# Masked self-attention, cross-attention and a top-2 expert feed-forward layer

A Trainium2 kernel in raw Bass, and a series of changes to it. Each change is traced through the code, then its result is given.

The kernel handles two batches per step over four steps. A prologue, a runtime loop and an epilogue are walked by every engine with its own handlers, and inside the loop the self-attention of step `it + 1` runs beside the cross-attention of step `it`. PE fills PSUM banks, and ScalarE and VectorE empty them, the `work` banks under the counts `work_full` and `work_free`. Queries and keys are split into three bfloat16 parts, the first written by ScalarE and the other two by VectorE for q and by Pool for k; SP stores the parts to DRAM and reloads them as stacked rows, ordered by `split`, `stored` and `stacked`. After the walk, tokens are scattered to expert slots by indirect DMA, the experts run in pairs, and the results are gathered, summed and normalised. `link` makes VectorE or Pool wait for its own last instruction where one operation depends on the one before.

## The inputs

The reference program's inputs, by name, type and shape:

~~~text
x: float32 [8, 256, 256]
ctx_1024: float32 [8, 256, 256]
L0_attn_Wqkv: float32 [768, 256]
L0_attn_bqkv: float32 [768]
L0_attn_Wo: float32 [256, 256]
L0_attn_bo: float32 [256]
L0_xattn_Wq: float32 [256, 256]
L0_xattn_bq: float32 [256]
L0_xattn_Wk: float32 [256, 256]
L0_xattn_bk: float32 [256]
L0_xattn_Wv: float32 [256, 256]
L0_xattn_bv: float32 [256]
L0_xattn_gamma: float32 [256]
L0_xattn_beta: float32 [256]
L0_ffn_w_router: float32 [256, 8]
L0_ffn_wi: float32 [8, 256, 1024]
L0_ffn_wo: float32 [8, 1024, 256]
~~~

## The kernel

This version passes the check below. Parts that the changes do not touch are left out, as marked.

~~~python
from contextlib import ExitStack
import concourse.bass as bass
from concourse import mybir
F32 = mybir.dt.float32
BF16 = mybir.dt.bfloat16
U32 = mybir.dt.uint32
ALU = mybir.AluOpType
ACT = mybir.ActivationFunctionType
AX = mybir.AxisListType.X
P = 128
B, T, D = 8, 256, 256
H, HD, WIN = 16, 16, 64
C = D // P
STEP_B = 2
ST = STEP_B * T
STEPS = B // STEP_B
TT = ST // P
QT = T // P
NT = B * QT
G = H // 4
Q_SLOTS = (0, 1, 0, 1, 2, 0)
K_SLOTS = (0, 0, 1, 1, 0, 2)
KR = 6 * HD
MR = 3
KEYS0 = {"s": 192, "c": 256}
E, TOPK, CAP, F = 8, 2, 160, 1024
GROUPS = 2
GT = NT // GROUPS
SLOTS = GROUPS * CAP
FC = F // P
FULL = SLOTS // P
REST = SLOTS - FULL * P
BAD = 4096.0
NEG = -3.0e38
EPS = 1e-5
PROLOGUE = (
# ... lines 37 to 42 left out
LOOP = (
# ... lines 44 to 53 left out
EPILOGUE = (
# ... lines 55 to 60 left out
WORK_JOBS = {"SF": 8, "CK": 4, "CV": 2, "CQ": 4, "M": 1, "Y1s": 2, "Y1c": 3, "Y2": 1, "Y3": 1, "R": 2, "W": 9}
WB = 2
W_LOADS = 10
def jobs_of(seg):
    return WORK_JOBS[seg[0] + seg[1] if seg[0] == "Y1" else seg[0]]
XB = 6
PAIR_JOBS = [(kind, i, n) for i in range(2) for kind, count in (("h", FC), ("y", FULL + 1)) for n in range(count)]
PER_BANK = [len(PAIR_JOBS[b::XB]) for b in range(XB)]
def expert_turn(job, it):
    kind, i, n = job
    if kind == "x":
        return XB + n, it * 2 + i
    n = PAIR_JOBS.index(job)
    return n % XB, it * PER_BANK[n % XB] + n // XB
# ... lines 75 to 89 left out
    def at(self, phase, seg, j):
        name, it = phase
        b, n = self.local[(name, seg, j)]
        if name == "loop":
            return b, it * self.total["loop"][b] + self.total["pro"][b] + n
        if name == "epi":
            return b, (STEPS - 1) * self.total["loop"][b] + self.total["pro"][b] + n
        return b, n
def wait(eng, sem, value):
    if not isinstance(value, int) or value > 0:
        eng.wait_ge(sem, value)
def attention_and_experts(nc: bass.Bass, a, out):
    turns = WorkTurns()
    with ExitStack() as ctx:
        def sb(name, shape, dt=F32):
            return ctx.enter_context(nc.sbuf_tensor(name, shape, dt))
        def sem(name):
            return ctx.enter_context(nc.semaphore(name))
        work = [ctx.enter_context(nc.psum_tensor(f"work{i}", [P, 512], F32)) for i in range(WB)]
        nat = [ctx.enter_context(nc.psum_tensor(f"nat{i}", [P, 512], F32)) for i in range(2)]
        byk = [ctx.enter_context(nc.psum_tensor(f"byk{i}", [P, 512], F32)) for i in range(2)]
        pv = ctx.enter_context(nc.psum_tensor("pv", [P, 512], F32))
        spare = ctx.enter_context(nc.psum_tensor("spare", [P, 512], F32))
# ... lines 113 to 139 left out
        ARENA_U = H * ST // 2
# ... lines 141 to 167 left out
        NM = GROUPS * E * TOPK * GT
# ... lines 169 to 184 left out
        WI, WO, HT_, XE, XET = C * F, FC * D, FC * SLOTS, (FULL + 1) * D, C * SLOTS
# ... lines 186 to 192 left out
        YE = FULL * D + P
# ... lines 194 to 196 left out
        part_dram = {k: nc.dram_tensor(f"part_{k}", [D, 3, ST], BF16).ap() for k in ("sq", "sk", "cq", "ck")}
        m_dram = nc.dram_tensor("m_rows", [MR, H, T], BF16).ap()
        x_dram = nc.dram_tensor("expert_x", [E * SLOTS, D], F32).ap()
        y_dram = nc.dram_tensor("expert_y", [E * SLOTS + 1, D], F32).ap()
# ... lines 201 to 221 left out
        stacked = {k: sem(f"stacked_{k}") for k in ("sq", "sk", "cq", "ck")}
        v_ready = sem("v_ready")
        mp_ready = sem("mp_ready")
        m_stored = sem("m_stored"); m_rows = sem("m_rows")
        exp_ready = sem("exp_ready")
        x1_ready = sem("x1_ready"); x2_ready = sem("x2_ready")
        x2_saved = sem("x2_saved")
        var_ready = sem("var_ready"); rstd_ready = sem("rstd_ready"); lnv_ready = sem("lnv_ready")
        dve_seq = sem("dve_seq"); pool_seq = sem("pool_seq")
        done = sem("done")
        def unit(step, layer, b):
            return step * 4 + (b if layer == "s" else 2 + b)
        def norms_before(step, layer, b):
            return step * 6 + (b if layer == "s" else 2 + 2 * b)
        def walk(handlers, fori):
            def run(plan, phase, s_step, c_step):
                for seg in plan:
                    f = handlers.get(seg[0])
                    if f is not None:
                        step = c_step if len(seg) > 1 and seg[1] == "c" else s_step
                        f(phase, seg, step, *seg[1:])
            run(PROLOGUE, ("pro", 0), 0, 0)
            with fori(0, STEPS - 1) as it:
                if "begin" in handlers:
                    handlers["begin"]()
                run(LOOP, ("loop", it), it + 1, it)
            if "begin" in handlers:
                handlers["begin"]()
            run(EPILOGUE, ("epi", 0), STEPS, STEPS - 1)
        def emptied(eng, phase, seg, *jobs):
            for j in jobs:
                b, n = turns.at(phase, seg, j)
                eng.wait_ge(work_free[b], n + 1)
        banks8 = [*work, *nat, *byk, pv, spare]
        def experts(eng, pair):
            with eng.Fori(0, E // 2 - 1) as it:
                pair(it, False)
            pair(E // 2 - 1, True)
        def ex_result(eng, job, it):
            b, n = expert_turn(job, it)
            eng.wait_ge(ex_free[b], n + 1)
        block = ctx.enter_context(nc.Block())
        @block.sync
        def _(sp):
# ... lines 266 to 275 left out
            for dst, src in ((bv["s"], a["L0_attn_bqkv"][2 * D:3 * D]), (bv["c"], a["L0_xattn_bv"]), (bo, a["L0_attn_bo"]),
                             (gamma, a["L0_xattn_gamma"]), (beta, a["L0_xattn_beta"])):
                sp.dma_start(dst[:, :], src.partition_broadcast(P)).then_inc(w_in, 16)
            for i in range(1, STEPS):
                sp.dma_start(xres[:, i * TT:(i + 1) * TT, :], x_v[:, i * TT:(i + 1) * TT, :]).then_inc(x_in, 16)
            for n in "qkv":
                sp.dma_start(wc[n][:, :, :], a[f"L0_xattn_W{n}"].rearrange("(c p) n -> p c n", p=P)).then_inc(w_in2, 16)
            sp.dma_start(wr[:, :, :], a["L0_ffn_w_router"].rearrange("(c p) e -> p c e", p=P)).then_inc(w_in2, 16)
            sp.wait_ge(zeros_ready, 1)
            sp.dma_start(x_dram.rearrange("(n p) d -> p n d", p=P),
                         zeros[:, :].unsqueeze(1).broadcast_to([P, E * SLOTS // P, D])).then_inc(cleared, 16)
            sp.dma_start(y_dram[E * SLOTS:E * SLOTS + 1, :], zeros[0:1, :]).then_inc(cleared, 16)
            ctx_v = a["ctx_1024"].rearrange("b (t p) d -> p (b t) d", p=P)
            part_v = {k: v.rearrange("(h r) s t -> r s h t", r=HD) for k, v in part_dram.items()}
            def held(*values):
                for v in values:
                    if not isinstance(v, int):
                        sp.compute_val(v)
                return values
            def stack_side(layer, side, step, waits):
                key = layer + side
                n_before = step * 2 + (0 if layer == "s" else 1)
                was_loaded, is_split, is_stored = held(step * (6 * 16), (n_before + 1) * C, (n_before + 1) * 16)
                waits = [(s, held(v)[0]) for s, v in waits]
                sp.wait_ge(split[side], is_split)
                wait(sp, stacked[key], was_loaded)
                sp.dma_start(part_dram[key].rearrange("(c p) s t -> p c s t", p=P), parts[side][:, :, :, :])\
                    .then_inc(stored[side], 16)
                for s, v in waits:
                    wait(sp, s, v)
                sp.wait_ge(stored[side], is_stored)
                slots = Q_SLOTS if side == "q" else K_SLOTS
                for i, part in enumerate(slots):
                    sp.dma_start(stack[key][i * HD:(i + 1) * HD, :, :], part_v[key][:, part, :, :])\
                        .then_inc(stacked[key], 16)
            def unit_used(layer, step):
                return [(pv_full, (unit(step, layer, 1) - 4 + 1) * G)]
            def SF(ph, seg, step):
                sp.dma_start(ctxin[:, :, :], ctx_v[:, bass.ds(step * TT, TT), :]).then_inc(ctx_in, 16)
                stack_side("s", "q", step, unit_used("s", step))
                if isinstance(step, int):
                    emptied(sp, ph, ("W",), 6, 7)
                stack_side("s", "k", step, [])
            def CQ(ph, seg, step):
                stack_side("c", "k", step, unit_used("c", step))
                stack_side("c", "q", step, [])
            def M(ph, seg, step, layer, b):
                were_loaded, are_stored = held(unit(step, layer, b) * 16, unit(step, layer, b) * 16 + 16)
                emptied(sp, ph, seg, 0)
                wait(sp, m_rows, were_loaded)
                sp.dma_start(m_dram.rearrange("m h t -> (m h) t"), mT[:, :]).then_inc(m_stored, 16)
                sp.wait_ge(m_stored, are_stored)
                sp.dma_start(stack[layer + "q"][KR:KR + MR, :, b * T:(b + 1) * T], m_dram).then_inc(m_rows, 16)
            walk({"SF": SF, "CQ": CQ, "M": M}, sp.Fori)
            sp.wait_ge(pv_full, 2 * B * G)
            wi_v = a["L0_ffn_wi"].rearrange("e (c p) f -> p e c f", p=P)
            wo_v = a["L0_ffn_wo"].rearrange("e (c p) d -> p e c d", p=P)
            def load_weights(e, i):
                sp.dma_start(wi[i], wi_v[:, bass.ds(e, 1), :, :].rearrange("p e c f -> p (e c) f")).then_inc(wi_in[i], 16)
                sp.dma_start(wo[i], wo_v[:, bass.ds(e, 1), :, :].rearrange("p e c f -> p (e c) f")).then_inc(wo_in[i], 16)
            def load_tokens(e, i):
                sp.dma_start(xe[i][:, 0:FULL, :], x_dram[bass.ds(e * SLOTS, FULL * P), :].rearrange("(t p) d -> p t d", p=P))\
                    .then_inc(xe_in[i], 16)
                sp.dma_start(xe[i][0:REST, FULL, :], x_dram[bass.ds(e * SLOTS + FULL * P, REST), :]).then_inc(xe_in[i], 16)
            for i in range(2):
                load_weights(i, i)
            sp.wait_ge(put_done, NT * TOPK * 16)
            for i in range(2):
                load_tokens(i, i)
            def pair(it, last):
                for i in range(2):
                    e = it * 2 + i
                    for n in range(FULL + 1):
                        ex_result(sp, ("y", i, n), it)
                    sp.dma_start(y_dram[bass.ds(e * SLOTS, FULL * P), :].rearrange("(t p) d -> p t d", p=P),
                                 ye[i][:, 0:FULL * D].rearrange("p (t d) -> p t d", t=FULL)).then_inc(y_stored[i], 16)
                    for n in range(2):
                        sp.dma_start(y_dram[bass.ds(e * SLOTS + FULL * P, REST), n * P:(n + 1) * P],
                                     ye[i][n * REST:(n + 1) * REST, FULL * D:YE]).then_inc(y_stored[i], 16)
                    if not last:
                        load_weights(e + 2, i)
# ... lines 357 to 365 left out
        def _(pe):
            def work_job(phase, seg, j, emit):
                b, n = turns.at(phase, seg, j)
                wait(pe, work_free[b], n)
                emit(work[b]).then_inc(work_full[b], 1)
            def transposes(bank, srcs):
                for i, src in enumerate(srcs):
                    last = nc.tensor.transpose(bank[:, i * P:(i + 1) * P], src, ident[:, :])
                return last
            def by_feature(bank, w, m):
                for c in range(C):
                    last = nc.tensor.matmul(bank[:, :], w[:, c, m * P:(m + 1) * P], xT[:, c, :], start=(c == 0), stop=(c == C - 1))
                return last
            def by_token(bank, w, t0):
                for t in range(2):
                    for c in range(C):
                        last = nc.tensor.matmul(bank[:, t * D:(t + 1) * D], xT[:, c, (t0 + t) * P:(t0 + t + 1) * P], w[:, c, :],
                                                start=(c == 0), stop=(c == C - 1))
                return last
            def chunks_in(phase, seg, src):
                for c in range(C):
                    work_job(phase, seg, c, lambda bank: transposes(bank, [src[:, t, c * P:(c + 1) * P] for t in range(TT)]))
            pe.wait_ge(consts, 1)
            pe.wait_ge(w_in, 16 * W_LOADS)
            for m in range(8):
# ... lines 391 to 408 left out
            def CK(ph, seg, step):
                pe.wait_ge(ctx_in, (step + 1) * 16)
                if isinstance(step, int):
                    pe.wait_ge(w_in2, 16 * 4)
                chunks_in(ph, seg, ctxin)
                emptied(pe, ph, seg, 0, 1)
                for m in range(C):
                    work_job(ph, seg, C + m, lambda bank: by_feature(bank, wc["k"], m))
            def CV(ph, seg, step):
                for n in range(2):
                    work_job(ph, seg, n, lambda bank: by_token(bank, wc["v"], 2 * n))
            def CQ(ph, seg, step):
                pe.wait_ge(x1_ready, (step + 1) * STEP_B)
                chunks_in(ph, seg, x1)
                emptied(pe, ph, seg, 0, 1)
                for m in range(C):
                    work_job(ph, seg, C + m, lambda bank: by_feature(bank, wc["q"], m))
            def bank_scores(bank, full, mask, pairs):
                n = mask.shape[1] * mask.shape[2]
                nc.tensor.matmul(bank[:, 0:n], identb[:, :], mask[:, :, :].rearrange("p a b -> p (a b)"), start=True, stop=False)
                w = mask.shape[2]
                for i, (lhsT, rhs) in enumerate(pairs):
                    last = nc.tensor.matmul(bank[:, i * w:(i + 1) * w], lhsT, rhs, start=False, stop=(i == len(pairs) - 1))
                last.then_inc(full, 1)
            def N(ph, seg, step, layer, b, g):
# ... lines 434 to 437 left out
                U = unit(step, layer, b)
# ... lines 439 to 447 left out
            def M(ph, seg, step, layer, b):
                pe.wait_ge(mp_ready, unit(step, layer, b) + 1)
                def rows(bank):
                    o = bank[:, :].bitcast(BF16)
                    for t in range(QT):
                        last = nc.tensor.transpose(o[:, t * P:(t + 1) * P], mp[:, t, :], identb[:, :])
                    return last
                work_job(ph, seg, 0, rows)
# ... lines 456 to 470 left out
            def T_(ph, seg, step, layer, b, g):
                q, k = stack[layer + "q"], stack[layer + "k"]
                U = unit(step, layer, b)
# ... lines 474 to 489 left out
            def Y1(ph, seg, step, layer, b):
                U = unit(step, layer, b)
                pe.wait_ge(yT_ready, (U + 1) * G)
                for t in range(QT):
                    work_job(ph, seg, t, lambda bank: transposes(bank, [yT[:, g, t * P:(t + 1) * P] for g in range(G)]))
                if layer == "c":
                    work_job(ph, seg, QT, lambda bank: transposes(
                        bank, [fq["c"][:, c, b * T + t * P:b * T + (t + 1) * P] for t in range(QT) for c in range(C)]))
            def Y2(ph, seg, step, layer, b):
                emptied(pe, ph, ("Y1", "s", b), 0, 1)
                work_job(ph, seg, 0, lambda bank: transposes(
                    bank, [ynat[:, t, c * P:(c + 1) * P] for c in range(C) for t in range(QT)]))
            def Y3(ph, seg, step, layer, b):
                emptied(pe, ph, ("Y2", "s", b), 0)
                def project(bank):
                    for t in range(QT):
                        for c in range(C):
                            last = nc.tensor.matmul(bank[:, t * D:(t + 1) * D], ynT[:, c, t * P:(t + 1) * P], woT[:, c, :],
                                                    start=(c == 0), stop=(c == C - 1))
                    return last
                work_job(ph, seg, 0, project)
            def R(ph, seg, step, layer, b):
                pe.wait_ge(x2_ready, step * STEP_B + b + 1)
                work_job(ph, seg, 0, lambda bank: transposes(
                    bank, [x2[:, t, c * P:(c + 1) * P] for c in range(C) for t in range(QT)]))
                emptied(pe, ph, seg, 0)
                def router(bank):
                    for t in range(QT):
                        for c in range(C):
                            last = nc.tensor.matmul(bank[:, t * 8:(t + 1) * 8], x2T[:, c, t * P:(t + 1) * P], wr[:, c, :],
                                                    start=(c == 0), stop=(c == C - 1))
                    return last
                work_job(ph, seg, 1, router)
            pe.wait_ge(consts, 2)
            walk({"SF": SF, "CK": CK, "CV": CV, "CQ": CQ, "N": N, "M": M, "T": T_, "Y1": Y1, "Y2": Y2, "Y3": Y3, "R": R}, pe.Fori)
            pe.wait_ge(choice_ready, 1)
            pe.wait_ge(consts, 2)
            nc.tensor.matmul(spare[:, 0:NM], tri[:, :], choice[:, :], start=True, stop=True)
            nc.tensor.matmul(spare[:, NM:2 * NM], onesb[:, :], choice[:, :], start=False, stop=True, skip_group_check=True)\
# ... lines 529 to 532 left out
            pe.wait_ge(routed, 1)
            def ex_job(job, it, emit):
                b, n = expert_turn(job, it)
                wait(pe, ex_free[b], n)
                emit(banks8[b]).then_inc(ex_full[b], 1)
            def tokens_T(i, it):
                pe.wait_ge(xe_in[i], it * 32 + 32)
                for c in range(C):
                    def emit(bank):
                        for t in range(FULL + 1):
                            n = P if t < FULL else REST
                            mm = nc.tensor.transpose(bank[:, t * P:t * P + n], xe[i][0:n, t, c * P:(c + 1) * P], ident[0:n, 0:n])
                        return mm
                    ex_job(("x", i, c), it, emit)
            def hidden(i, it):
                pe.wait_ge(wi_in[i], it * 16 + 16)
                for f in range(FC):
                    def emit(bank):
                        for c in range(C):
                            mm = nc.tensor.matmul(bank[:, 0:SLOTS], wi[i][:, c, f * P:(f + 1) * P], xeT[i][:, c, :],
                                                  start=(c == 0), stop=(c == C - 1))
                        return mm
                    ex_job(("h", i, f), it, emit)
            def output(i, it):
# ... lines 557 to 559 left out
                for t in range(FULL):
                    def emit(bank):
                        for f in range(FC):
                            mm = nc.tensor.matmul(bank[:, 0:D], hT[i][:, f, t * P:(t + 1) * P], wo[i][:, f, :],
                                                  start=(f == 0), stop=(f == FC - 1))
                        return mm
                    ex_job(("y", i, t), it, emit)
                def rest(bank):
                    for f in range(FC):
                        for n in range(2):
                            mm = nc.tensor.matmul(bank[n * REST:(n + 1) * REST, 0:P], hT[i][:, f, FULL * P:SLOTS],
                                                  wo[i][:, f, n * P:(n + 1) * P], start=(f == 0), stop=(f == FC - 1),
                                                  skip_group_check=True)
                    return mm
                ex_job(("y", i, FULL), it, rest)
            def pair(it, last):
                for i in range(2):
                    for c in range(C):
                        ex_result(pe, ("x", i, c), it)
                    hidden(i, it)
                    if not (last and i == 1):
                        tokens_T(1 - i, it + i)
                    output(i, it)
# ... lines 583 to 585 left out
        def _(act):
            nc.scalar.preload_act_table_set("natural_log_exp_and_others")
            def take(phase, seg, j, emit):
                b, n = turns.at(phase, seg, j)
                act.wait_ge(work_full[b], n + 1)
                return emit(work[b]).then_inc(work_free[b], 1)
            def copy_out(phase, seg, j, dst, cols=512):
                take(phase, seg, j, lambda bank: nc.scalar.activation(dst, bank[:, 0:cols] if dst.ndim == 2 else
                     bank[:, 0:cols].rearrange("p (a b) -> p a b", a=dst.shape[1]), ACT.Copy))
            def xT_out(ph, seg):
                for c in range(C):
                    copy_out(ph, seg, c, xT[:, c, :])
            def f_out(phase, seg, j, dst, part, func, bias, scale):
                def emit(bank):
                    nc.scalar.activation(dst, bank[:, :], func, bias=bias, scale=scale)
                    return nc.scalar.activation(part, bank[:, :], func, bias=bias, scale=scale)
                take(phase, seg, j, emit)
            for m in range(8):
                dst = wqkvT[:, :, m * P:(m + 1) * P] if m < 6 else woT[:, :, (m - 6) * P:(m - 5) * P]
                copy_out(("pro", 0), ("W",), m, dst, cols=2 * P)
            def q_step(step, layer):
                return step * 2 + (0 if layer == "s" else 1)
            def SF(ph, seg, step):
                xT_out(ph, seg)
                if isinstance(step, int):
                    emptied(act, ph, ("W",), 8)
                    act.wait_ge(consts, 2)
                wait(act, stored["q"], q_step(step, "s") * 16)
                for m in range(C):
                    f_out(ph, seg, C + m, fq["s"][:, m, :], parts["q"][:, m, 0, :], ACT.Identity, bias[:, 0, m:m + 1], 0.25)
                wait(act, stored["k"], q_step(step, "s") * 16)
                for m in range(C):
                    f_out(ph, seg, 2 * C + m, fk[:, m, :], parts["k"][:, m, 0, :], ACT.Identity, bias[:, 0, C + m:C + m + 1], 1.0)
            def CK(ph, seg, step):
                xT_out(ph, seg)
                act.wait_ge(stored["k"], q_step(step, "c") * 16)
                for m in range(C):
                    f_out(ph, seg, C + m, fk[:, m, :], parts["k"][:, m, 0, :], ACT.Relu, bias[:, 1, C + m:C + m + 1], 1.0)
            def CQ(ph, seg, step):
                xT_out(ph, seg)
                act.wait_ge(stored["q"], q_step(step, "c") * 16)
                for m in range(C):
                    f_out(ph, seg, C + m, fq["c"][:, m, :], parts["q"][:, m, 0, :], ACT.Relu, bias[:, 1, m:m + 1], 0.25)
            def M(ph, seg, step, layer, b):
                U = unit(step, layer, b)
                wait(act, m_stored, U * 16)
                take(ph, seg, 0, lambda bank: nc.scalar.activation(mT[:, :], bank[0:MR * H, :].bitcast(BF16)[:, 0:T], ACT.Copy))
            def yT_out(U, g):
                act.wait_ge(pv_full, U * G + g + 1)
                nc.scalar.activation(yT[:, g, :], pv[:, 0:T], ACT.Copy).then_inc(yT_ready, 1)
            def T_(ph, seg, step, layer, b, g):
                U = unit(step, layer, b)
                n0 = KEYS0[layer]
                wait(act, pv_full, U * G + g - 1)
                for i in range(3):
                    job = 3 * g + i
                    act.wait_ge(byk_full[job % 2], U * 6 + job // 2 + 1)
                    if i < 2:
                        dst, src = probs[:, g % 2, 2 * i:2 * i + 2, 0:n0], byk[job % 2][:, 0:2 * n0].rearrange("p (a b) -> p a b", a=2)
                    else:
                        dst, src = probs[:, g % 2, :, 256:384], byk[job % 2][:, :].rearrange("p (a b) -> p a b", a=4)
                    nc.scalar.activation(dst, src, ACT.Exp).then_inc(exp_ready, 1)
                if g > 0:
                    yT_out(U, g - 1)
                if g == G - 1:
                    yT_out(U, g)
            def rstd_of(number):
                act.wait_ge(var_ready, number + 1)
                nc.scalar.activation(lnv[:, :], mv[:, :, 1], ACT.Ln, bias=eps[:, :]).then_inc(lnv_ready, 1)
                act.wait_ge(lnv_ready, number + 1)
                nc.scalar.activation(rstd[:, :], lnv[:, :], ACT.Exp, scale=-0.5).then_inc(rstd_ready, 1)
            def Y1(ph, seg, step, layer, b):
                if layer == "c":
                    for i in range(2):
                        rstd_of(norms_before(step, layer, b) + i)
            def Y3(ph, seg, step, layer, b):
                rstd_of(norms_before(step, layer, b))
            def Y2(ph, seg, step, layer, b):
                copy_out(ph, seg, 0, ynT[:, :, :])
            def R(ph, seg, step, layer, b):
                copy_out(ph, seg, 0, x2T[:, :, :])
            walk({"SF": SF, "CK": CK, "CQ": CQ, "M": M, "T": T_, "Y1": Y1, "Y2": Y2, "Y3": Y3, "R": R}, act.Fori)
            act.wait_ge(diff_ready, 1)
            nc.scalar.activation(expd[:, :, :], diff[:, :, :], ACT.Exp).then_inc(expd_ready, 1)
            def ex_take(job, it, emit):
                b, n = expert_turn(job, it)
                act.wait_ge(ex_full[b], n + 1)
                emit(banks8[b]).then_inc(ex_free[b], 1)
            def tokens_T(i, it):
                if i == 0 and isinstance(it, int) and it == 0:
                    act.wait_ge(routed, 1)
                for c in range(C):
                    ex_take(("x", i, c), it, lambda bank: nc.scalar.activation(xeT[i][:, c, :], bank[:, 0:SLOTS], ACT.Copy))
            def pair(it, last):
                for i in range(2):
                    for f in range(0, FC, 2):
                        ex_take(("h", i, f), it, lambda bank: nc.scalar.activation(hT[i][:, f, :], bank[:, 0:SLOTS], ACT.Relu))
                    if not (last and i == 1):
                        tokens_T(1 - i, it + i)
                    wait(act, y_stored[i], it * 48)
                    ex_take(("y", i, 1), it, lambda bank: nc.scalar.activation(ye[i][:, D:2 * D], bank[:, 0:D], ACT.Copy))
            tokens_T(0, 0)
# ... lines 688 to 691 left out
        def _(dve):
            V = nc.vector
            seq = [0]
            def link(ins):
                seq[0] += 1
                ins.then_inc(dve_seq, 1)
                dve.wait_ge(dve_seq, seq[0])
            def begin():
                seq[0] = 0
                dve.sem_clear(dve_seq)
            def split23(dst, f, rest, last_sem, before):
                wait(dve, last_sem, before)
                link(V.tensor_tensor(rest, f, dst[0], ALU.subtract))
                link(V.tensor_copy(dst[1], rest))
                V.tensor_tensor(dst[2], rest, dst[1], ALU.subtract).then_inc(last_sem, 1)
            bk, n = turns.at(("pro", 0), ("W",), 8)
            dve.wait_ge(work_full[bk], n + 1)
            by_col = work[bk][:, 0:4 * C].rearrange("p (l m) -> p l m", l=2)
            V.tensor_scalar(bias[:, :, 0:C], by_col[:, :, 0:C], 0.25, None, ALU.mult)
            V.tensor_copy(bias[:, :, C:2 * C], by_col[:, :, C:2 * C]).then_inc(work_free[bk], 1)
            dve.wait_ge(w_in, 16 * W_LOADS)
            def q_split(ph, seg, layer, n_before):
                for m in range(C):
                    emptied(dve, ph, seg, C + m)
                    split23([parts["q"][:, m, i, :] for i in range(3)], fq[layer][:, m, :], resq[:, :], split["q"],
                            n_before * C + m)
            def v_out(ph, seg, j0, layer, step):
                wait(dve, pv_full, (unit(step, layer, 1) - 4 + 1) * G)
                for n in range(2):
                    b, cnt = turns.at(ph, seg, j0 + n)
                    dve.wait_ge(work_full[b], cnt + 1)
                    v = vone[layer][:, 2 * n:2 * n + 2, :, 0:HD]
                    bvb = bv[layer][:, :].unsqueeze(1).broadcast_to([P, 2, D]).rearrange("p t (h d) -> p t h d", h=H)
                    src = work[b][:, :].rearrange("p (t h d) -> p t h d", t=2, h=H)
                    if layer == "s":
                        V.tensor_tensor(v, src, bvb, ALU.add).then_inc(work_free[b], 1)
                    else:
                        V.tensor_tensor(v, src, bvb, ALU.add).then_inc(work_free[b], 1)
                        emptied(dve, ph, seg, j0 + n)
                        V.tensor_scalar(v, v, 0.0, None, ALU.max).then_inc(v_ready, 1)
            def SF(ph, seg, step):
                q_split(ph, seg, "s", step * 2)
                v_out(ph, seg, 3 * C, "s", step)
            def CV(ph, seg, step):
                v_out(ph, seg, 0, "c", step)
            def CQ(ph, seg, step):
                q_split(ph, seg, "c", step * 2 + 1)
            def N(ph, seg, step, layer, b, g):
                U = unit(step, layer, b)
                for i in range(3):
# ... lines 742 to 746 left out
                    else:
                        w = mq1[layer].shape[2]
                        dst = negm[:, 1, 4 * g + 2 * i - 2:4 * g + 2 * i]
                        src = bank[:, 0:2 * w].rearrange("p (h k) -> p h k", h=2)
                    V.tensor_reduce(dst, src, AX, ALU.max, negate=True).then_inc(nat_free[job % 2], 1)
                if g == G - 1:
                    for n in range(2):
                        dve.wait_ge(nat_free[n], (U + 1) * 6)
                    wait(dve, m_stored, U * 16)
                    link(V.tensor_copy(mp[:, :, 0:H], negm[:, :, :]))
                    split23([mp[:, :, i * H:(i + 1) * H] for i in range(3)], negm[:, :, :], rm[:, :, :], mp_ready, U)
            def norm(number, dst_of, last):
                for t in range(QT):
                    i = V.bn_stats(stats[:, t, :], r[:, t, :])
                link(i)
                for t in range(QT):
                    i = V.bn_aggr(mv[:, t, :], stats[:, t, :])
                i.then_inc(var_ready, 1)
                dve.wait_ge(rstd_ready, number + 1)
                link(V.tensor_tensor(newton[:, :], rstd[:, :], rstd[:, :], ALU.mult))
                link(V.scalar_tensor_tensor(out=newton[:, :], in0=mv[:, :, 1], scalar=EPS, in1=newton[:, :], op0=ALU.add, op1=ALU.mult))
                link(V.tensor_scalar(newton[:, :], newton[:, :], -0.5, 1.5, ALU.mult, ALU.add))
                link(V.tensor_tensor(rstd[:, :], rstd[:, :], newton[:, :], ALU.mult))
                for t in range(QT):
                    i = V.tensor_scalar(dst_of(t), r[:, t, :], mv[:, t, 0:1], rstd[:, t:t + 1], ALU.subtract, ALU.mult)
                last(i)
            def Y1(ph, seg, step, layer, b):
# ... lines 774 to 786 left out
                                       in1=ynat[:, :, :], op0=ALU.mult, op1=ALU.add).then_inc(work_free[bk], 1)
                emptied(dve, ph, seg, QT)
                norm(norms_before(step, layer, b), lambda t: r[:, t, :], link)
                link(V.tensor_tensor(r[:, :, :], r[:, :, :], gamma[:, :].unsqueeze(1).broadcast_to([P, QT, D]), ALU.mult))
                link(V.tensor_tensor(r[:, :, :], r[:, :, :], beta[:, :].unsqueeze(1).broadcast_to([P, QT, D]), ALU.add))
                link(V.tensor_tensor(r[:, :, :], r[:, :, :], x1[:, b * QT:(b + 1) * QT, :], ALU.add))
                wait(dve, x2_saved, step * STEP_B + b)
                norm(norms_before(step, layer, b) + 1, lambda t: x2[:, t, :], lambda i: i.then_inc(x2_ready, 1))
            def Y3(ph, seg, step, layer, b):
                bk, n = turns.at(ph, seg, 0)
                dve.wait_ge(work_full[bk], n + 1)
                dve.wait_ge(xb_ready, step + 1)
                V.tensor_tensor(r[:, :, :], work[bk][:, :].rearrange("p (t d) -> p t d", t=QT), xb[:, b * QT:(b + 1) * QT, :],
                                ALU.add).then_inc(work_free[bk], 1)
                emptied(dve, ph, seg, 0)
                norm(norms_before(step, layer, b), lambda t: x1[:, b * QT + t, :], lambda i: i.then_inc(x1_ready, 1))
            def R(ph, seg, step, layer, b):
                bk, n = turns.at(ph, seg, 1)
                dve.wait_ge(work_full[bk], n + 1)
                V.tensor_copy(logits[:, bass.ds((step * STEP_B + b) * QT, QT), :],
                              work[bk][:, 0:QT * 8].rearrange("p (t e) -> p t e", t=QT)).then_inc(work_free[bk], 1)
# ... lines 808 to 816 left out
            link(V.tensor_copy(idxf[:, :, :], topi[:, :, 0:TOPK]))
            dve.wait_ge(consts, 2)
            by_choice = choice[:, :].rearrange("p (g e k t) -> p g t e k", g=GROUPS, e=E, k=TOPK)
            for g in range(GROUPS):
# ... lines 821 to 847 left out
            V.tensor_copy(get[:, :], flat).then_inc(routed, 1)
            def ex_take(job, it, emit):
                b, n = expert_turn(job, it)
                dve.wait_ge(ex_full[b], n + 1)
                emit(banks8[b]).then_inc(ex_free[b], 1)
            def pair(it, last):
                for i in range(2):
                    for f in range(1, FC, 2):
                        ex_take(("h", i, f), it, lambda bank: V.tensor_scalar(hT[i][:, f, :], bank[:, 0:SLOTS], 0.0, None, ALU.max))
                    wait(dve, y_stored[i], it * 48)
                    ex_take(("y", i, 0), it, lambda bank: V.tensor_copy(ye[i][:, 0:D], bank[:, 0:D]))
                    ex_take(("y", i, FULL), it, lambda bank: V.tensor_copy(ye[i][:, FULL * D:YE], bank[:, 0:P]))
            experts(dve, pair)
            for n in range(NT // QT):
                dve.wait_ge(got_sem[n], QT * TOPK * 16)
                wait(dve, out_ready, n)
                for k in range(TOPK):
                    for t in range(QT):
# ... lines 866 to 868 left out
                    link(i)
                wait(dve, out_stored[n % 2], n // 2 * 16)
                norm(6 * STEPS + n, lambda t: xin[:, (n % 2) * QT + t, :], lambda i: i.then_inc(out_ready, 1))
        @block.gpsimd
        def _(pool):
            g_ = nc.gpsimd
            seq = [0]
            def link(ins):
                seq[0] += 1
                ins.then_inc(pool_seq, 1)
                pool.wait_ge(pool_seq, seq[0])
            def begin():
                seq[0] = 0
                pool.sem_clear(pool_seq)
            g_.memset(ident[:, :], 0.0)
            link(g_.memset(identb[:, :], 0.0))
            g_.affine_select(out=identb[:, :], in_=identb[:, :], compare_op=ALU.not_equal, fill=1.0, base=0,
                             pattern=[[-1, P]], channel_multiplier=1)
            g_.affine_select(out=ident[:, :], in_=ident[:, :], compare_op=ALU.not_equal, fill=1.0, base=0,
                             pattern=[[-1, P]], channel_multiplier=1).then_inc(consts, 1)
            g_.memset(eps[:, :], EPS)
            g_.memset(mp[:, :, :], 0.0)
            for layer in "sc":
                g_.memset(vone[layer][:, :, :, :], 1.0)
            masks = [mq0["s"], mq0["c"], mq1["s"], mq1["c"], mk0["s"], mk0["c"], mk1["s"], mk1["c"]]
            for m in masks:
                last = g_.memset(m[:, :, :], 0.0)
            link(last)
            def keep(m, base, cm, step):
                return g_.affine_select(out=m[:, :, :], in_=m[:, :, :], compare_op=ALU.is_ge, fill=NEG, base=base,
                                        pattern=[[0, m.shape[1]], [step, m.shape[2]]], channel_multiplier=cm)
# ... lines 900 to 917 left out
            link(g_.iota(iota_e[:, :], [[1, E]], base=0, channel_multiplier=0, allow_small_or_imprecise_dtypes=True))
            g_.memset(goes_on[:, :].rearrange("p (a b) -> p a b", b=TOPK * GT)[:, :, 0:1], 0.0).then_inc(zeros_ready, 1)
            pool.wait_ge(zeros_ready, 1)
            g_.affine_select(out=tri[:, :], in_=tri[:, :], compare_op=ALU.is_ge, fill=0.0, base=0,
                             pattern=[[1, P]], channel_multiplier=-1).then_inc(consts, 1)
            pool.wait_ge(consts, 2)
            def k_split(ph, seg, j0, n_before):
                for m in range(C):
                    emptied(pool, ph, seg, j0 + m)
                    p = [parts["k"][:, m, i, :] for i in range(3)]
                    wait(pool, split["k"], n_before * C + m)
                    link(g_.tensor_tensor(resk[:, :], fk[:, m, :], p[0], ALU.subtract))
                    link(g_.tensor_copy(p[1], resk[:, :]))
                    g_.tensor_tensor(p[2], resk[:, :], p[1], ALU.subtract).then_inc(split["k"], 1)
            def SF(ph, seg, step):
                if isinstance(step, int):
                    pool.wait_ge(x_in, 16 * STEPS)
                else:
                    g_.tensor_copy(xin[:, :, :], xres[:, bass.ds(step * TT, TT), :]).then_inc(xin_ready, 1)
                    pool.wait_ge(xin_ready, step)
                    pool.wait_ge(x1_ready, step * STEP_B)
                if isinstance(step, int):
                    pool.wait_ge(w_in, 16 * W_LOADS)
                g_.tensor_tensor(xb[:, :, :], xin[:, :, :], bo[:, :].unsqueeze(1).broadcast_to([P, TT, D]), ALU.add)\
                    .then_inc(xb_ready, 1)
                k_split(ph, seg, 2 * C, step * 2)
                if isinstance(step, int):
                    emptied(pool, ph, ("W",), 6, 7)
                    pool.wait_ge(split["k"], C)
                    link(g_.memset(stack["sk"][KR:KR + MR, :, :], 1.0))
                    g_.memset(stack["ck"][KR:KR + MR, :, :], 1.0).then_inc(ones_ready, 1)
                    pool.wait_ge(ones_ready, 1)
            def CQ(ph, seg, step):
                k_split(ph, ("CK",), C, step * 2 + 1)
            def R(ph, seg, step, layer, b):
                n = step * STEP_B + b
                pool.wait_ge(x2_ready, n + 1)
                g_.tensor_copy(xres[:, bass.ds(n * QT, QT), :], x2[:, :, :]).then_inc(x2_saved, 1)
            walk({"begin": begin, "SF": SF, "CQ": CQ, "R": R}, pool.Fori)
            pool.wait_ge(routed, 1)
            pool.wait_ge(cleared, 32)
            pool.wait_ge(x2_saved, B)
            for tile in range(NT):
                for k in range(TOPK):
                    col = (tile // GT) * (TOPK * GT) + k * GT + tile % GT
                    pool.indirect_dma_start(out=x_dram, out_offset=bass.IndirectOffsetOnAxis(ap=put[:, col:col + 1], axis=0),
                                            in_=xres[:, tile, :], in_offset=None, bounds_check=E * SLOTS - 1, oob_is_err=False)\
                        .then_inc(put_done, 16)
            for i in range(2):
                pool.wait_ge(y_stored[i], (E // 2) * 48)
            for tile in range(NT):
                for k in range(TOPK):
# ... lines 970 to 973 left out
_INS = ["x", "ctx_1024", "L0_attn_Wqkv", "L0_attn_bqkv", "L0_attn_Wo", "L0_attn_bo", "L0_xattn_Wq", "L0_xattn_bq",
        "L0_xattn_Wk", "L0_xattn_bk", "L0_xattn_Wv", "L0_xattn_bv", "L0_xattn_gamma", "L0_xattn_beta",
        "L0_ffn_w_router", "L0_ffn_wi", "L0_ffn_wo"]
def kernel(**inputs):
# ... lines 978 to 982 left out
    for name in _INS:
        array = np.ascontiguousarray(inputs[name])
        arrays[f"in_{name}"] = array
        a[name] = nc.dram_tensor(f"in_{name}", array.shape, mybir.dt.from_np(array.dtype), kind="ExternalInput").ap()
    out = nc.dram_tensor("out", [B, T, D], F32, kind="ExternalOutput").ap()
# ... lines 988 to 991 left out
~~~

## The check

Each version is built for the chip and then run in the instruction-level simulator with its race detector on. The run must end, and the outputs must be finite and agree with the reference within bounds. A version can fail by a data race (a PSUM bank conflict among them), a semaphore race, a deadlock, NaN or inf, wrong values, a read of memory that it has not written, or a refusal by the build. The simulator fills memory that was never written with NaN and refuses most reads of bytes that still belong to an earlier tile.

## Change 1, to the kernel above

~~~diff
--- before.py
+++ after.py
@@ -248,6 +248,8 @@
             if "begin" in handlers:
                 handlers["begin"]()
             run(EPILOGUE, ("epi", 0), STEPS, STEPS - 1)
+        def plain(eng):
+            eng.wait_ge(consts, 1)
         def emptied(eng, phase, seg, *jobs):
             for j in jobs:
                 b, n = turns.at(phase, seg, j)
@@ -287,23 +289,16 @@
             sp.dma_start(y_dram[E * SLOTS:E * SLOTS + 1, :], zeros[0:1, :]).then_inc(cleared, 16)
             ctx_v = a["ctx_1024"].rearrange("b (t p) d -> p (b t) d", p=P)
             part_v = {k: v.rearrange("(h r) s t -> r s h t", r=HD) for k, v in part_dram.items()}
-            def held(*values):
-                for v in values:
-                    if not isinstance(v, int):
-                        sp.compute_val(v)
-                return values
             def stack_side(layer, side, step, waits):
                 key = layer + side
                 n_before = step * 2 + (0 if layer == "s" else 1)
-                was_loaded, is_split, is_stored = held(step * (6 * 16), (n_before + 1) * C, (n_before + 1) * 16)
-                waits = [(s, held(v)[0]) for s, v in waits]
-                sp.wait_ge(split[side], is_split)
-                wait(sp, stacked[key], was_loaded)
+                sp.wait_ge(split[side], (n_before + 1) * C)
+                wait(sp, stacked[key], step * (6 * 16))
                 sp.dma_start(part_dram[key].rearrange("(c p) s t -> p c s t", p=P), parts[side][:, :, :, :])\
                     .then_inc(stored[side], 16)
                 for s, v in waits:
                     wait(sp, s, v)
-                sp.wait_ge(stored[side], is_stored)
+                sp.wait_ge(stored[side], (n_before + 1) * 16)
                 slots = Q_SLOTS if side == "q" else K_SLOTS
                 for i, part in enumerate(slots):
                     sp.dma_start(stack[key][i * HD:(i + 1) * HD, :, :], part_v[key][:, part, :, :])\
@@ -320,11 +315,11 @@
                 stack_side("c", "k", step, unit_used("c", step))
                 stack_side("c", "q", step, [])
             def M(ph, seg, step, layer, b):
-                were_loaded, are_stored = held(unit(step, layer, b) * 16, unit(step, layer, b) * 16 + 16)
+                U = unit(step, layer, b)
                 emptied(sp, ph, seg, 0)
-                wait(sp, m_rows, were_loaded)
+                wait(sp, m_rows, U * 16)
                 sp.dma_start(m_dram.rearrange("m h t -> (m h) t"), mT[:, :]).then_inc(m_stored, 16)
-                sp.wait_ge(m_stored, are_stored)
+                sp.wait_ge(m_stored, U * 16 + 16)
                 sp.dma_start(stack[layer + "q"][KR:KR + MR, :, b * T:(b + 1) * T], m_dram).then_inc(m_rows, 16)
             walk({"SF": SF, "CQ": CQ, "M": M}, sp.Fori)
             sp.wait_ge(pv_full, 2 * B * G)
@@ -347,6 +342,7 @@
                     e = it * 2 + i
                     for n in range(FULL + 1):
                         ex_result(sp, ("y", i, n), it)
+                    plain(sp)
                     sp.dma_start(y_dram[bass.ds(e * SLOTS, FULL * P), :].rearrange("(t p) d -> p t d", p=P),
                                  ye[i][:, 0:FULL * D].rearrange("p (t d) -> p t d", t=FULL)).then_inc(y_stored[i], 16)
                     for n in range(2):
@@ -699,8 +695,8 @@
             def begin():
                 seq[0] = 0
                 dve.sem_clear(dve_seq)
-            def split23(dst, f, rest, last_sem, before):
-                wait(dve, last_sem, before)
+            def split3(dst, f, rest, last_sem):
+                link(V.tensor_copy(dst[0], f))
                 link(V.tensor_tensor(rest, f, dst[0], ALU.subtract))
                 link(V.tensor_copy(dst[1], rest))
                 V.tensor_tensor(dst[2], rest, dst[1], ALU.subtract).then_inc(last_sem, 1)
@@ -711,10 +707,10 @@
             V.tensor_copy(bias[:, :, C:2 * C], by_col[:, :, C:2 * C]).then_inc(work_free[bk], 1)
             dve.wait_ge(w_in, 16 * W_LOADS)
             def q_split(ph, seg, layer, n_before):
+                wait(dve, stored["q"], n_before * 16)
                 for m in range(C):
                     emptied(dve, ph, seg, C + m)
-                    split23([parts["q"][:, m, i, :] for i in range(3)], fq[layer][:, m, :], resq[:, :], split["q"],
-                            n_before * C + m)
+                    split3([parts["q"][:, m, i, :] for i in range(3)], fq[layer][:, m, :], resq[:, :], split["q"])
             def v_out(ph, seg, j0, layer, step):
                 wait(dve, pv_full, (unit(step, layer, 1) - 4 + 1) * G)
                 for n in range(2):
@@ -753,8 +749,7 @@
                     for n in range(2):
                         dve.wait_ge(nat_free[n], (U + 1) * 6)
                     wait(dve, m_stored, U * 16)
-                    link(V.tensor_copy(mp[:, :, 0:H], negm[:, :, :]))
-                    split23([mp[:, :, i * H:(i + 1) * H] for i in range(3)], negm[:, :, :], rm[:, :, :], mp_ready, U)
+                    split3([mp[:, :, i * H:(i + 1) * H] for i in range(3)], negm[:, :, :], rm[:, :, :], mp_ready)
             def norm(number, dst_of, last):
                 for t in range(QT):
                     i = V.bn_stats(stats[:, t, :], r[:, t, :])
@@ -922,10 +917,12 @@
                              pattern=[[1, P]], channel_multiplier=-1).then_inc(consts, 1)
             pool.wait_ge(consts, 2)
             def k_split(ph, seg, j0, n_before):
+                wait(pool, stored["k"], n_before * 16)
                 for m in range(C):
                     emptied(pool, ph, seg, j0 + m)
+                    plain(pool)
                     p = [parts["k"][:, m, i, :] for i in range(3)]
-                    wait(pool, split["k"], n_before * C + m)
+                    link(g_.tensor_copy(p[0], fk[:, m, :]))
                     link(g_.tensor_tensor(resk[:, :], fk[:, m, :], p[0], ALU.subtract))
                     link(g_.tensor_copy(p[1], resk[:, :]))
                     g_.tensor_tensor(p[2], resk[:, :], p[1], ALU.subtract).then_inc(split["k"], 1)
~~~

The change drops `held` and its callers' precomputed thresholds, adds `plain` waits, and replaces `split23` with `split3`, so VectorE and Pool also write the first part, after waits on `stored` instead of `split`. Two things are to be checked: whether `resq`, `rm` and `resk` are rewritten only after their last read, and whether ScalarE's writes of `parts` part 0 are ordered against the new copies.

`link` raises `dve_seq` or `pool_seq` when its instruction completes, and the same engine waits for that count. A split's closing subtraction reads `rest` and raises only `last_sem`. The next split now opens with `link(V.tensor_copy(dst[0], f))`, or on Pool `link(g_.tensor_copy(p[0], fk[:, m, :]))`, ahead of the subtraction that writes `rest`. VectorE's queue is strict FIFO. The Trainium skill's GPSIMD Engine Reference has each core take its share in order and an instruction complete only when all eight are done. The awaited copy therefore stands behind the earlier read, for `resq`, `rm` and `resk` alike.

In `f_out` the write of `part` is the second activation, the one that raises `work_free`. `emptied` waits for it before either engine copies into part 0. In the other direction, ScalarE's next write waits for `stored` at `q_step` times 16, and SP starts that store only when `split[side]` reaches `(n_before + 1) * C`, counted by subtractions behind the copies. `plain` asks for `consts` at 1, which Pool raises during setup. Without `held`, SP's waits receive the same expressions that `held` returned.

Verdict: it passes the check.

Result: the version passed the check.

## Change 2, to the kernel above

~~~diff
--- before.py
+++ after.py
@@ -925,7 +925,6 @@
                 for m in range(C):
                     emptied(pool, ph, seg, j0 + m)
                     p = [parts["k"][:, m, i, :] for i in range(3)]
-                    wait(pool, split["k"], n_before * C + m)
                     link(g_.tensor_tensor(resk[:, :], fk[:, m, :], p[0], ALU.subtract))
                     link(g_.tensor_copy(p[1], resk[:, :]))
                     g_.tensor_tensor(p[2], resk[:, :], p[1], ALU.subtract).then_inc(split["k"], 1)
~~~

The change removes from `k_split` the Pool wait on `split["k"]` that preceded the first subtraction for each `m`. Two things are to be checked: whether every Pool read of `resk` for one `m` is finished before the next subtraction writes `resk`, and whether `emptied` alone orders ScalarE's writes of `fk` and `parts["k"]` before the Pool reads them.

Per `m`, Pool runs three operations. The first two sit in `link`, so each is awaited. The third, `g_.tensor_tensor(p[2], resk[:, :], p[1], ALU.subtract)`, reads `resk` and raises only `split["k"]`. With C = 2, the prologue's `SF` goes from that read at m = 0 to m = 1, where the one wait left is `emptied(pool, ph, seg, j0 + m)`. ScalarE raises that `work_free` count after job 5, and at step 0 its wait on `stored["k"]` has value 0 and is skipped, so the count says nothing about Pool's subtraction. `pool_seq` reaches only the m = 0 copy, one instruction short. The m = 1 subtraction writes `resk` unordered against the read, which is a data race.

`emptied` does hold for the inputs: `f_out` writes `fk` first and the part second, the second carries `work_free`, and ScalarE is strict FIFO.

By the Trainium skill's GPSIMD Engine Reference, each core finishes its share of one instruction before the next, on the same partitions here, so a chip would keep the values. The detector still demands a semaphore.

Verdict: it fails with a data race.

Result: the version failed with a data race.

~~~text
RaceCondition: Single-core race (core 0)
WRITE(resk) without proper synchronization with prior op READ(resk) which is Pool instruction #46, but this WRITE is only synchronized with Pool instructions through #45.
Prior Instruction I-4878 :  PL TensorTensor wait:S[pool_seq]>=7 out=[dt.bfloat16@parts_k_set+1024:[[3072, 128], [1, 512]]] in=[dt.float32@resk_set:[[512, 128], [1, 512]], dt.bfloat16@parts_k_set+512:[[3072, 128], [1, 512]]] op=AluOpType.subtract  update:S[split_k]++1
Current Instruction I-4880 :  PL TensorTensor wait:S[work_free0]>=8 out=[dt.float32@resk_set:[[512, 128], [1, 512]]] in=[dt.float32@fk_set+512:[[1024, 128], [1, 512]], dt.bfloat16@parts_k_set+1536:[[3072, 128], [1, 512]]] op=AluOpType.subtract  update:S[pool_seq]++1
~~~

## Change 3, to the kernel above

~~~diff
--- before.py
+++ after.py
@@ -295,15 +295,13 @@
             def stack_side(layer, side, step, waits):
                 key = layer + side
                 n_before = step * 2 + (0 if layer == "s" else 1)
-                was_loaded, is_split, is_stored = held(step * (6 * 16), (n_before + 1) * C, (n_before + 1) * 16)
-                waits = [(s, held(v)[0]) for s, v in waits]
-                sp.wait_ge(split[side], is_split)
-                wait(sp, stacked[key], was_loaded)
+                sp.wait_ge(split[side], (n_before + 1) * C)
+                wait(sp, stacked[key], step * (6 * 16))
                 sp.dma_start(part_dram[key].rearrange("(c p) s t -> p c s t", p=P), parts[side][:, :, :, :])\
                     .then_inc(stored[side], 16)
                 for s, v in waits:
                     wait(sp, s, v)
-                sp.wait_ge(stored[side], is_stored)
+                sp.wait_ge(stored[side], (n_before + 1) * 16)
                 slots = Q_SLOTS if side == "q" else K_SLOTS
                 for i, part in enumerate(slots):
                     sp.dma_start(stack[key][i * HD:(i + 1) * HD, :, :], part_v[key][:, part, :, :])\
~~~

The change makes `stack_side` pass its thresholds for `split`, `stacked`, `stored` and the `waits` list directly as expressions, while `M` still computes its own through `held`. Two things are to be checked: whether SP has registers enough for these expressions beside its DMA starts inside the loop, and whether each wait in `stack_side` compares against the current step's value.

`held` calls `sp.compute_val(v)` and then returns `values`, so the kernel's waits already received the expressions themselves, after three or four of them had been evaluated together. Now each is evaluated at its own wait, one at a time. The seven DMA starts in `stack_side`, one store and six loads, index by `key`, `side`, `i` and `part` only; none uses `step`, so their addresses take no value from the loop counter. SP's demand there does not grow, and `M` is untouched.

In the loop `walk` gives `SF` and `CQ` alike the step `it + 1`, since their segments carry no layer, and `n_before` is built from it. A split adds C = 2, a store 16 and six loads 96, which match `(n_before + 1) * C`, `(n_before + 1) * 16` and `step * (6 * 16)`. The `pv_full` entry still comes from `unit_used`. SP already evaluates such expressions per trip without `held`: `emptied(sp, ph, seg, 0)` passes a count in `it` to `eng.wait_ge`. Each store therefore follows its own split and the previous reload, and each reload follows its own store.

Verdict: it passes the check.

Result: the version passed the check.

## Change 4, on top of change 1

~~~diff
--- before.py
+++ after.py
@@ -342,7 +342,6 @@
                     e = it * 2 + i
                     for n in range(FULL + 1):
                         ex_result(sp, ("y", i, n), it)
-                    plain(sp)
                     sp.dma_start(y_dram[bass.ds(e * SLOTS, FULL * P), :].rearrange("(t p) d -> p t d", p=P),
                                  ye[i][:, 0:FULL * D].rearrange("p (t d) -> p t d", t=FULL)).then_inc(y_stored[i], 16)
                     for n in range(2):
@@ -591,11 +590,8 @@
             def xT_out(ph, seg):
                 for c in range(C):
                     copy_out(ph, seg, c, xT[:, c, :])
-            def f_out(phase, seg, j, dst, part, func, bias, scale):
-                def emit(bank):
-                    nc.scalar.activation(dst, bank[:, :], func, bias=bias, scale=scale)
-                    return nc.scalar.activation(part, bank[:, :], func, bias=bias, scale=scale)
-                take(phase, seg, j, emit)
+            def f_out(phase, seg, j, dst, func, bias, scale):
+                take(phase, seg, j, lambda bank: nc.scalar.activation(dst, bank[:, :], func, bias=bias, scale=scale))
             for m in range(8):
                 dst = wqkvT[:, :, m * P:(m + 1) * P] if m < 6 else woT[:, :, (m - 6) * P:(m - 5) * P]
                 copy_out(("pro", 0), ("W",), m, dst, cols=2 * P)
@@ -606,22 +602,22 @@
                 if isinstance(step, int):
                     emptied(act, ph, ("W",), 8)
                     act.wait_ge(consts, 2)
-                wait(act, stored["q"], q_step(step, "s") * 16)
+                wait(act, split["q"], q_step(step, "s") * C)
                 for m in range(C):
-                    f_out(ph, seg, C + m, fq["s"][:, m, :], parts["q"][:, m, 0, :], ACT.Identity, bias[:, 0, m:m + 1], 0.25)
-                wait(act, stored["k"], q_step(step, "s") * 16)
+                    f_out(ph, seg, C + m, fq["s"][:, m, :], ACT.Identity, bias[:, 0, m:m + 1], 0.25)
+                wait(act, split["k"], q_step(step, "s") * C)
                 for m in range(C):
-                    f_out(ph, seg, 2 * C + m, fk[:, m, :], parts["k"][:, m, 0, :], ACT.Identity, bias[:, 0, C + m:C + m + 1], 1.0)
+                    f_out(ph, seg, 2 * C + m, fk[:, m, :], ACT.Identity, bias[:, 0, C + m:C + m + 1], 1.0)
             def CK(ph, seg, step):
                 xT_out(ph, seg)
-                act.wait_ge(stored["k"], q_step(step, "c") * 16)
+                act.wait_ge(split["k"], q_step(step, "c") * C)
                 for m in range(C):
-                    f_out(ph, seg, C + m, fk[:, m, :], parts["k"][:, m, 0, :], ACT.Relu, bias[:, 1, C + m:C + m + 1], 1.0)
+                    f_out(ph, seg, C + m, fk[:, m, :], ACT.Relu, bias[:, 1, C + m:C + m + 1], 1.0)
             def CQ(ph, seg, step):
                 xT_out(ph, seg)
-                act.wait_ge(stored["q"], q_step(step, "c") * 16)
+                act.wait_ge(split["q"], q_step(step, "c") * C)
                 for m in range(C):
-                    f_out(ph, seg, C + m, fq["c"][:, m, :], parts["q"][:, m, 0, :], ACT.Relu, bias[:, 1, m:m + 1], 0.25)
+                    f_out(ph, seg, C + m, fq["c"][:, m, :], ACT.Relu, bias[:, 1, m:m + 1], 0.25)
             def M(ph, seg, step, layer, b):
                 U = unit(step, layer, b)
                 wait(act, m_stored, U * 16)
~~~

The change removes `plain(sp)` before the `y_dram` stores, makes `f_out` write only `fq` or `fk`, and has ScalarE wait on `split` instead of `stored`. Two things are to be checked: whether the `split` thresholds keep ScalarE from overwriting `fq` and `fk` before their last read, and whether the `y_dram` stores still start only after the `ex_result` waits on `ex_free`.

`split3` and `k_split` read `f` in a linked copy and a linked subtraction; the increment of `split` sits on the last subtraction, behind both. Each split adds C = 2. Before "s", `q_step(step, "s") * C` is 4·step, all splits of earlier steps; before "c" it is 4·step + 2, which adds this step's self split. `fk`, shared by both layers, is thus rewritten after Pool's reads, and `fq` after VectorE's. `Y1` on PE also reads `fq["c"]`; ScalarE's next write there waits for `work_full` of a later step's projection, and matmuls complete in program order. Part 0 now belongs to the splits, which wait for `stored` at `n_before * 16`.

With FULL = 2, SP calls `ex_result` for jobs 0, 1 and 2 of each expert. VectorE writes `ye` in jobs 0 and 2, ScalarE in job 1, and each write raises `ex_free`. For i = 0 the banks are 2, 3 and 4, awaited at `it`·4 + 2, `it`·4 + 2 and `it`·3 + 2. Those waits remain; `plain(sp)` only asked for `consts` at 1.

Verdict: it passes the check.

Result: the version passed the check.

## Change 5, to the kernel above

~~~diff
--- before.py
+++ after.py
@@ -225,7 +225,7 @@
         m_stored = sem("m_stored"); m_rows = sem("m_rows")
         exp_ready = sem("exp_ready")
         x1_ready = sem("x1_ready"); x2_ready = sem("x2_ready")
-        x2_saved = sem("x2_saved")
+        x2_free = sem("x2_free")
         var_ready = sem("var_ready"); rstd_ready = sem("rstd_ready"); lnv_ready = sem("lnv_ready")
         dve_seq = sem("dve_seq"); pool_seq = sem("pool_seq")
         done = sem("done")
@@ -790,7 +790,7 @@
                 link(V.tensor_tensor(r[:, :, :], r[:, :, :], gamma[:, :].unsqueeze(1).broadcast_to([P, QT, D]), ALU.mult))
                 link(V.tensor_tensor(r[:, :, :], r[:, :, :], beta[:, :].unsqueeze(1).broadcast_to([P, QT, D]), ALU.add))
                 link(V.tensor_tensor(r[:, :, :], r[:, :, :], x1[:, b * QT:(b + 1) * QT, :], ALU.add))
-                wait(dve, x2_saved, step * STEP_B + b)
+                dve.wait_ge(x2_free, step * STEP_B + b + 1)
                 norm(norms_before(step, layer, b) + 1, lambda t: x2[:, t, :], lambda i: i.then_inc(x2_ready, 1))
             def Y3(ph, seg, step, layer, b):
                 bk, n = turns.at(ph, seg, 0)
@@ -886,7 +886,7 @@
                              pattern=[[-1, P]], channel_multiplier=1)
             g_.affine_select(out=ident[:, :], in_=ident[:, :], compare_op=ALU.not_equal, fill=1.0, base=0,
                              pattern=[[-1, P]], channel_multiplier=1).then_inc(consts, 1)
-            g_.memset(eps[:, :], EPS)
+            g_.memset(eps[:, :], EPS).then_inc(x2_free, 1)
             g_.memset(mp[:, :, :], 0.0)
             for layer in "sc":
                 g_.memset(vone[layer][:, :, :, :], 1.0)
@@ -952,11 +952,11 @@
             def R(ph, seg, step, layer, b):
                 n = step * STEP_B + b
                 pool.wait_ge(x2_ready, n + 1)
-                g_.tensor_copy(xres[:, bass.ds(n * QT, QT), :], x2[:, :, :]).then_inc(x2_saved, 1)
+                g_.tensor_copy(xres[:, bass.ds(n * QT, QT), :], x2[:, :, :]).then_inc(x2_free, 1)
             walk({"begin": begin, "SF": SF, "CQ": CQ, "R": R}, pool.Fori)
             pool.wait_ge(routed, 1)
             pool.wait_ge(cleared, 32)
-            pool.wait_ge(x2_saved, B)
+            pool.wait_ge(x2_free, B + 1)
             for tile in range(NT):
                 for k in range(TOPK):
                     col = (tile // GT) * (TOPK * GT) + k * GT + tile % GT
~~~

The change renames `x2_saved` to `x2_free`, adds an increment on the `eps` memset, and raises the thresholds that VectorE and Pool wait for by one. Two things are to be checked: whether each `norm` into `x2` starts only after Pool's copy of the previous `x2` into `xres`, and whether `B + 1` is reached only after all copies that the indirect DMAs read.

Let n be `step * STEP_B + b`. Pool alone raises `x2_free`: once at the `eps` memset, ahead of the walk, and once per `R` copy from `x2` into `xres`. VectorE waits for n + 1, which is the memset plus copies 0 to n − 1. Since one engine raises the count in order, the wait passes only when the copy of the previous `x2` has been read out. For n = 0 the threshold is 1, met by the memset, which depends on no VectorE work. Copy n waits for `x2_ready` at n + 1, raised by norm n, while norm n needs no copy later than n − 1, so the two engines alternate without a circle.

`R` runs once per batch and B = 8, so the count ends at 1 + 8 = 9, which is `B + 1`. Reaching 9 takes all eight copies. Each copy fills QT = 2 tiles of `xres`, and 8·2 = 16 = NT tiles are what the indirect DMAs read. ScalarE's use of `eps` keeps its order through `consts` at 2.

Verdict: it passes the check.

Result: the version passed the check.
